# A change to a kernel

A Trainium2 kernel in raw Bass. Each change is traced through the code before it is run; then its result is given, and at the end why.

## The inputs

From the reference program:

~~~python
kernel_name = 'mk_gnn_resnorm_d1_gnn_r8_a9337d'
_drawn_inputs = setup_inputs
def setup_inputs(seed: int=0):
    np.random.seed(seed)
    _w = jnp.asarray
    def _rec_inputs():
        import jax
        import jax.numpy as jnp
        _gk = jax.random.key(seed)
        x = -0.000202 + 1 * jax.random.normal(jax.random.fold_in(_gk, 1), (12500, 64), jnp.float32)
        _s = jax.random.randint(jax.random.fold_in(_gk, 2), (100000,), 0, 12500, jnp.int32)
        _d = jax.random.randint(jax.random.fold_in(_gk, 3), (100000,), 0, 12500, jnp.int32)
        _loop = jnp.arange(12500, dtype=jnp.int32)
        src = jnp.concatenate([_s, _d, _loop])
        dst = jnp.concatenate([_d, _s, _loop])
        _o = jnp.argsort(dst, stable=True)
        src = src[_o]
        dst = dst[_o]
        edge_attr_16 = -5.3897e-05 + 0.999841 * jax.random.normal(jax.random.fold_in(_gk, 11), (212500, 16), jnp.float32)
        return (x, src, dst, edge_attr_16)
    x, src, dst, edge_attr_16 = _rec_inputs()
    def _L0_gnn_setup():
        import jax, jax.numpy as jnp
        import numpy as np
        N, E, D, ED, H, O = (12500, 200000, 64, 16, 64, 64)
        key = jax.random.key(seed)
        ks = jax.random.split(key, 8)
        fan_in = 2 * D + ED
        s = 1.0 / np.sqrt(fan_in)
        return {'x': jax.random.normal(ks[0], (N, D), dtype=jnp.float32), 'edge_attr': jax.random.normal(ks[1], (E, ED), dtype=jnp.float32), 'edge_index': jax.random.randint(ks[2], (2, E), 0, N, dtype=jnp.int32), 'W1': jax.random.normal(ks[3], (fan_in, H), dtype=jnp.float32) * s, 'b1': jnp.zeros((H,), dtype=jnp.float32), 'W2': jax.random.normal(ks[4], (2 * H + ED, H), dtype=jnp.float32) * s, 'b2': jnp.zeros((H,), dtype=jnp.float32), 'W3': jax.random.normal(ks[5], (2 * H + ED, O), dtype=jnp.float32) * s, 'b3': jnp.zeros((O,), dtype=jnp.float32)}
    _L0_gnn_all = _L0_gnn_setup()
    _L0_gnn_in = {k: v for k, v in _L0_gnn_all.items() if k in ('W1', 'b1', 'W2', 'b2', 'W3', 'b3')}
    del _L0_gnn_all
    return {'x': x, 'src': src, 'dst': dst, 'edge_attr_16': edge_attr_16, 'L0_gnn_W1': _L0_gnn_in['W1'], 'L0_gnn_b1': _L0_gnn_in['b1'], 'L0_gnn_W2': _L0_gnn_in['W2'], 'L0_gnn_b2': _L0_gnn_in['b2'], 'L0_gnn_W3': _L0_gnn_in['W3'], 'L0_gnn_b3': _L0_gnn_in['b3']}
def setup_inputs(seed=0):
    import zlib
    import numpy as np
    out = dict(_drawn_inputs(seed))
    spreads = {'L0_gnn_b1': (0.0, 0.1), 'L0_gnn_b2': (0.0, 0.577), 'L0_gnn_b3': (0.0, 0.8)}
    factors = {}
    for name, (base, spread) in spreads.items():
        noise = np.random.default_rng([zlib.crc32(name.encode()), seed]).standard_normal(out[name].shape)
        drawn = base * np.exp(spread * noise) if base else spread * noise
        out[name] = jnp.asarray(drawn.astype(out[name].dtype))
    for name, factor in factors.items():
        out[name] = (out[name] * factor).astype(out[name].dtype)
    return out
~~~

## The kernel

This version passes the check below. Parts that the changes do not touch are left out, as marked.

~~~python
import concourse.bass as bass
from concourse import mybir
from contextlib import ExitStack
def gnn_kernel(nc, x, src, dst, edge_attr, weights, out):
    fp32 = mybir.dt.float32
    bf16 = mybir.dt.bfloat16
    fp16 = mybir.dt.float16
    i32 = mybir.dt.int32
    ALU = mybir.AluOpType
    ACT = mybir.ActivationFunctionType
    X = mybir.AxisListType.X
    N, D = x.shape
    E, ED = edge_attr.shape
    P = nc.NUM_PARTITIONS
    LAYERS = len(weights)
    TILES = -(-N // P)
    NP = TILES * P
    NODE_REST = N - (TILES - 1) * P
    J = 11
    W = 11
    SLOTS = J * W
    GROUP = P * J
    RING = 4
    ALL_GROUPS = -(-E // GROUP)
    ROUNDS0 = -(-ALL_GROUPS // RING)
    GROUPS = ROUNDS0 * RING
    COUNTED = 75
    PER_ROUND = RING
    CROUNDS, CREST = divmod(COUNTED, PER_ROUND)
    ROUNDS = (ALL_GROUPS - COUNTED) // RING
    assert COUNTED + ROUNDS * RING == ALL_GROUPS and CREST and CROUNDS < ROUNDS
    assert ALL_GROUPS > P >= GROUPS - P
    LAST = ALL_GROUPS - 1
    REST = E - LAST * GROUP
    REST_P, REST_J = divmod(REST, J)
    S = D + ED + 1
    PARTS = 3
    THIRD = 34
    THIRDS = [range(0, THIRD), range(THIRD, 2 * THIRD), range(2 * THIRD, TILES)]
    BPER_ROUND = RING // 2
    BROUNDS, BREST = divmod(COUNTED, BPER_ROUND)
    assert BREST == 1 and BROUNDS < ROUNDS0
    PEELED = min(BROUNDS, ROUNDS0 - 2)
    BANK = 512
    KEYS = THIRD * W
    CRING = 4
    PLACED = [len(range(r, COUNTED * len(THIRDS), CRING)) for r in range(CRING)]
    BT = 7
    B = BT * P
    BATCHES = TILES // BT
    assert BATCHES * BT == TILES and KEYS <= BANK and SLOTS <= P
    KEYS_IN_BANK = BANK // COUNTED
    SHIFT = P.bit_length() - 1
    EPS = 1e-5
    CONSTS = 6 + 2 * LAYERS
    STEPS = 6
    DMA = 16
    USES = [0] + [ROUNDS0 + ROUNDS * n for n in range(LAYERS)]
    MAX_PAIRS = LAYERS * 2 * GROUPS * TILES
    feats = [x] + [nc.dram_tensor(f"feats_{n}", (NP, D), fp32).ap() for n in range(1, LAYERS)]
    counts = nc.dram_tensor("counts", (COUNTED, len(THIRDS), P, THIRD * SLOTS), bf16).ap()
    src_groups = src[0:LAST * GROUP].rearrange("(g p j) -> p g j", p=P, j=J)
# ... lines 63 to 65 left out
    with ctx:
        def sb(name, shape, dt=fp32):
            return ctx.enter_context(nc.sbuf_tensor(name, shape, dt))
        def pb(name, shape):
            return ctx.enter_context(nc.psum_tensor(name, shape, fp32))
        def sem(name):
            return ctx.enter_context(nc.semaphore(name))
        sums = sb("sums", [S, NP + P])
        rows = sb("rows", [P, RING, J, S])
        masks = sb("masks", [P, 2, J, P])
        src_all = sb("src_all", [P, GROUPS, J], i32)
        dst_rel = sb("dst_rel", [P, GROUPS, J])
        src_stage = sb("src_stage", [P, RING, J], i32)
# ... lines 79 to 88 left out
        parts = sb("parts", [P, TILES, PARTS, D], bf16)
        blocks_flat = sb("blocks", [P, CRING * THIRD * SLOTS], bf16)
        blocks = blocks_flat[:, :].rearrange("p (r t s) -> p r t s", r=CRING, t=THIRD)
# ... lines 92 to 101 left out
        wide_row = sb("wide_row", [1, COUNTED], i32)
        any_wide_f = sb("any_wide_f", [1, 1])
        any_wide = sb("any_wide", [1, 1], i32)
        slot_sums = sb("slot_sums", [SLOTS, D])
        h_rows = sb("h_rows", [P, 2, BT, D])
        h_turned = sb("h_turned", [D, 2, B])
        batch_sums = sb("batch_sums", [S, 2, B])
        z = sb("z", [P, BT, D])
        node_rows = sb("node_rows", [P, 2, BT, D])
        x_rows = sb("x_rows", [P, 2, BT, D])
        left = sb("left", [P, BT, D])
# ... lines 113 to 123 left out
        def early_list(n):
            return early[:, n * GROUP:(n + 1) * GROUP].rearrange("g (c e) -> g c e", c=J)
# ... lines 126 to 129 left out
        build = pb("build", [P, 4, BANK])
        turn_ps = pb("turn_ps", [P, BANK])
        iota_ps = pb("iota_ps", [P, BANK])
# ... lines 133 to 139 left out
        slots_ps = turn_ps[0:SLOTS, 0:PARTS * D]
        def per_node(v):
            return v[:, :].rearrange("p (t a) -> p t a", a=1).to_broadcast([P, BT, D])
# ... lines 143 to 155 left out
        src_staged = [sem(f"src_staged{s}") for s in range(RING)]
        rows_landed = [sem(f"rows_landed{s}") for s in range(RING)]
        rows_used = [sem(f"rows_used{s}") for s in range(RING)]
        attr_landed = [sem(f"attr_landed{s}") for s in range(RING)]
        attr_copied = [sem(f"attr_copied{s}") for s in range(RING)]
        masks_ready = sem("masks_ready")
# ... lines 162 to 165 left out
        chunk_kept = sem("chunk_kept")
# ... lines 167 to 169 left out
        block_used = [sem(f"block_used{r}") for r in range(CRING)]
        slots_summed = sem("slots_summed")
        slots_taken = sem("slots_taken")
        wide_staged = sem("wide_staged")
        wide_landed = sem("wide_landed")
        wide_used = sem("wide_used")
        layer_summed = sem("layer_summed")
        h_loaded = [sem(f"h_loaded{b}") for b in range(2)]
        x_loaded = [sem(f"x_loaded{b}") for b in range(2)]
# ... lines 179 to 195 left out
        def slots_building(i):
            return RING if i < BROUNDS else 2 * BREST if i == BROUNDS else 0
        def placed_before(layer, i, u):
            return i * (len(THIRDS) * PER_ROUND // CRING) + ((layer - 1) * PLACED[u % CRING] + u // CRING)
        block = ctx.enter_context(nc.Block())
        @block.sync
        def _(sp):
            sp.wait_ge(lists_cleared, 2)
# ... lines 204 to 211 left out
                sp.dma_start(held, edges[0:COUNTED * GROUP].rearrange("(g c e) -> g c e", c=J, e=P)
                             ).then_inc(chunks_loaded, DMA)
            def load_attr(i, s):
                g = i * RING + s
                if not isinstance(i, int) or g < LAST:
                    sp.dma_start(attr_stage[:, s, :], attr_groups[g, :, :]).then_inc(attr_landed[s], DMA)
                elif g == LAST:
                    sp.dma_start(attr_stage[0:REST_P, s, :],
                                 edge_attr[LAST * GROUP:LAST * GROUP + REST_P * J, :]
                                 .rearrange("(p j) c -> p (j c)", j=J)).then_inc(attr_landed[s], DMA)
                    sp.dma_start(attr_stage[REST_P:REST_P + 1, s, 0:REST_J * ED],
                                 edge_attr[E - REST_J:E, :].rearrange("(p j) c -> p (j c)", p=1)
                                 ).then_inc(attr_landed[s], DMA)
# ... lines 225 to 227 left out
                sp.dma_start(w_own[n][:, :], w[0:D, :]).then_inc(w_loaded, DMA)
                sp.dma_start(w_sum[n][0:D + ED, 0:D], w[D:2 * D + ED, :]).then_inc(w_loaded, DMA)
                sp.dma_start(w_sum[n][D + ED:S, 0:D], b.rearrange("(a d) -> a d", a=1)).then_inc(w_loaded, DMA)
            def store_counts(i, s):
                b = s // 2
                sp.wait_ge(chunk_kept, (i * RING + (s + 1)) * J)
                if s % 2 == 0:
                    sp.dma_start(counts[i * BPER_ROUND + b, 0:2, :, :].rearrange("u p c -> p u c"),
                                 blocks[:, 0:2, :, :].rearrange("p u t s -> p u (t s)")
                                 ).then_inc(two_thirds_stored, DMA)
                else:
                    sp.dma_start(counts[i * BPER_ROUND + b, 2, :, :],
                                 blocks[:, 2 + b, :, :].rearrange("p t s -> p (t s)")
                                 ).then_inc(third_stored[b], DMA)
            def first_round(i, building, more=True):
                for s in range(RING):
                    if more:
                        sp.wait_ge(attr_copied[s], i + 1)
                        load_attr(i + 1, s)
                    if s < building:
                        store_counts(i, s)
            with sp.Fori(0, PEELED) as i:
                first_round(i, RING)
            for i in range(PEELED, ROUNDS0):
                first_round(i, slots_building(i), i < ROUNDS0 - 1)
            def load_rows(table, into, loaded, batch, slot):
                last = isinstance(batch, int) and batch == BATCHES - 1
                count = NODE_REST if last and table is x else P
                sp.dma_start(into[:, slot, 0:BT - 1, :],
                             table[bass.ds(batch * B, (BT - 1) * P), :].rearrange("(t p) d -> p t d", p=P)
                             ).then_inc(loaded[slot], DMA)
                sp.dma_start(into[0:count, slot, BT - 1, :],
                             table[bass.ds(batch * B + (BT - 1) * P, count), :]).then_inc(loaded[slot], DMA)
            def store_out(batch, slot):
                last = isinstance(batch, int) and batch == BATCHES - 1
                count = NODE_REST if last else P
                sp.dma_start(out[bass.ds(batch * B, (BT - 1) * P), :].rearrange("(t p) d -> p t d", p=P),
                             node_rows[:, slot, 0:BT - 1, :]).then_inc(nodes_stored[slot], DMA)
                sp.dma_start(out[bass.ds(batch * B + (BT - 1) * P, count), :],
                             node_rows[0:count, slot, BT - 1, :]).then_inc(nodes_stored[slot], DMA)
# ... lines 268 to 290 left out
                    def load_blocks(i, count):
                        for u in range(len(THIRDS) * count):
                            r = u % CRING
                            sp.wait_ge(block_used[r], placed_before(layer, i, u) + 1)
                            sp.dma_start(blocks[:, r, :, :].rearrange("p t s -> p (t s)"),
                                         counts[i * PER_ROUND + u // len(THIRDS), u % len(THIRDS), :, :]
                                         ).then_inc(block_loaded[r], DMA)
# ... lines 298 to 314 left out
        def _(pool):
# ... lines 316 to 333 left out
            def gather(layer, s, landed):
                for j in range(J):
                    nc.gpsimd.indirect_dma_start(
                        rows[:, s, j, 0:D], None, feats[layer],
                        bass.IndirectOffsetOnAxis(ap=src_stage[:, s, j:j + 1], axis=0),
                    ).then_inc(landed, DMA)
            wides = pool.alloc_register("pool_wides")
            pool.reg_mov(wides, 0)
            for layer in range(LAYERS):
                if layer:
                    for slot in range(2):
                        pool.wait_ge(nodes_stored[slot], DMA * layer * BATCHES // 2)
                with pool.Fori(0, ROUNDS if layer else ROUNDS0) as i:
                    use = pool.compute_val(i + (USES[layer] + 1))
                    for s in range(RING):
                        pool.wait_ge(src_loaded, 3 * DMA)
                        pool.wait_ge(src_staged[s], use)
                        pool.wait_ge(rows_used[s], use)
                        gather(layer, s, rows_landed[s])
                if layer:
                    pool.wait_ge(lists_ready, 1)
                    pool.wait_ge(rows_used[0], USES[layer + 1] + 1)
                    some = pool.value_load(any_wide[0:1, 0:1], min_val=0, max_val=1)
                    with pool.If(some > 0):
                        with pool.Fori(0, COUNTED) as g:
                            is_wide = pool.value_load(wide_row[0:1, bass.ds(g, 1)], min_val=0, max_val=1)
                            with pool.If(is_wide > 0):
                                count = pool.snap(wides, min_val=0, max_val=LAYERS * COUNTED)
# ... lines 362 to 376 left out
        def _(act):
            for handed, count in handed_back["ACT"]:
                act.sem_inc(handed, count)
            def stage(layer, i, s, first_group):
                if layer or not isinstance(i, int) or i:
                    act.wait_ge(rows_landed[s], (i + USES[layer]) * (J * DMA))
                nc.scalar.copy(src_stage[:, s, :], src_all[:, i * RING + (first_group + s), :]).then_inc(src_staged[s], 1)
            def place_attr(i, s):
                g = i * RING + s
                static = isinstance(i, int)
                loads = i + 1 if not static or g < LAST else i + 2 if g == LAST else i
                act.wait_ge(attr_landed[s], loads * DMA)
                act.wait_ge(rows_used[s], i + 1)
                nc.scalar.copy(rows[:, s, :, D:D + ED],
                               attr_stage[:, s, :].rearrange("p (j c) -> p j c", c=ED)
                               ).then_inc(attr_copied[s], 1)
            def keep_counts(i, s):
                uses = i * BPER_ROUND + s // 2 if s % 2 == 0 else i
                if not isinstance(i, int) or uses:
                    act.wait_ge(two_thirds_stored if s % 2 == 0 else third_stored[s // 2], uses * DMA)
                for c in range(J):
                    act.wait_ge(chunk_built, i * (RING * J) + (s * J + c + 1))
                    bank = (s * J + c) % 2 * 2
                    if s % 2 == 0:
                        nc.scalar.copy(
                            blocks[:, 0:2, :, c * W:(c + 1) * W],
                            build[:, bank:bank + 2, 0:KEYS].rearrange("p b (t w) -> p b t w", w=W),
                        ).then_inc(chunk_kept, 1)
                    else:
                        nc.scalar.copy(
                            blocks[:, 2 + s // 2, :, c * W:(c + 1) * W],
                            build[:, bank, 0:KEYS].rearrange("p (t w) -> p t w", w=W),
                        ).then_inc(chunk_kept, 1)
            def first_round(i, building, more=True):
                for s in range(RING):
                    if s == 0:
                        stage(0, i, RING - 1, 0)
                    elif more:
                        stage(0, i + 1, s - 1, 0)
                    if s < RING - 1:
                        place_attr(i, s + 1)
                    elif more:
                        place_attr(i + 1, 0)
                    if s < building:
                        keep_counts(i, s)
            act.wait_ge(src_loaded, 3 * DMA)
            for s in range(RING - 1):
                stage(0, 0, s, 0)
            place_attr(0, 0)
            first_round(0, RING)
            with act.Fori(1, PEELED) as i:
# ... lines 428 to 430 left out
            def keep_h(layer, b, slot):
                act.wait_ge(h_in_psum, b + (layer * BATCHES + 1))
                act.wait_ge(conv_ready, b + (layer * BATCHES + 1))
                nc.scalar.copy(batch_sums[:, slot, :], sums[:, bass.ds(b * B, B)]).then_inc(sums_kept, 1)
                nc.scalar.copy(h_turned[:, slot, :], turn_h_ps[0:D, 0:B]).then_inc(h_kept, 1)
# ... lines 436 to 447 left out
                                         scale=1.0 / D).then_inc(std_ready, 1)
            for layer in range(LAYERS):
                if layer:
                    with act.Fori(0, ROUNDS) as i:
                        for s in range(RING):
                            stage(layer, i, s, COUNTED)
                keep_h(layer, 0, 0)
                if layer == 0:
                    for slot in range(2):
# ... lines 457 to 463 left out
        def _(dve):
            steps = [0]
            def ordered(ins):
                ins.then_inc(dve_step, 1)
                steps[0] += 1
                dve.wait_ge(dve_step, steps[0])
            for handed, count in handed_back["DVE"]:
                dve.sem_inc(handed, count)
            nc.vector.memset(src_all[:, LAST:GROUPS, :], 0).then_inc(lists_cleared, 1)
            nc.vector.memset(dst_all[:, LAST:GROUPS, :], NP - 1).then_inc(lists_cleared, 1)
            nc.vector.memset(rows[:, :, :, S - 1:S], 1.0)
            nc.vector.memset(eps[:, :], EPS)
            nc.vector.memset(zeros[:, :], 0.0)
            nc.vector.memset(blank[:, :], 0.0)
            ordered(nc.vector.memset(sums[:, :], 0.0))
# ... lines 479 to 528 left out
                last = nc.vector.tensor_copy(some_keys, build[:, q, 0:some_keys.shape[1]])
            last.then_inc(lists_ready, 1)
            dve.wait_ge(lists_ready, 1)
            pairs = dve.alloc_register("dve_pairs")
            before = dve.alloc_register("dve_before")
            slot_pairs = dve.alloc_register("dve_slot_pairs")
            dve.reg_mov(pairs, 0)
# ... lines 536 to 538 left out
            def take_part(layer, k, node):
                width = D if layer else S
                dve.wait_ge(part_ready, k + 1)
                dve.wait_ge(part_taken, k + 1)
                here = sums[0:width, bass.ds(node, P)]
                return nc.vector.tensor_tensor(here, part[0:width, (k + 1) % 2, 0:P], here, ALU.add)
            def load_spans(regs, g, count):
                dve.load(regs[0:2 * count], span[0:1, bass.ds(g, count), :])
            def mask_pairs(layer, span_of_group, make_mask, between=None):
                node_reg, windows_reg = span_of_group
                windows = dve.snap(windows_reg, min_val=1, max_val=TILES)
                def mask_pair(w):
                    k = dve.snap(pairs, min_val=0, max_val=MAX_PAIRS)
                    make_mask(k, w).then_inc(masks_ready, 1)
                    take_part(layer, k, dve.snap(before, min_val=0, max_val=NP - 1)).then_inc(part_taken, 1)
                    dve.reg_add(before, node_reg, 0)
                    dve.reg_add(node_reg, node_reg, P)
                    dve.reg_add(pairs, pairs, 1)
                mask_pair(0)
                if between:
                    between()
                with dve.If(windows > 1):
                    with dve.Fori(1, windows) as w:
                        mask_pair(w)
            def mask_group(layer, g, span, between=None):
                def make_mask(k, w):
                    return nc.vector.scalar_tensor_tensor(
                        out=masks[:, k % 2, :, :],
                        in0=dst_rel[:, g, :].rearrange("p (j a) -> p j a", a=1).to_broadcast([P, J, P]),
                        scalar=window_base[:, bass.ds(w, 1)],
                        in1=iota.rearrange("p (a n) -> p a n", a=1).to_broadcast([P, J, P]),
                        op0=ALU.subtract, op1=ALU.is_equal)
                mask_pairs(layer, span, make_mask, between)
            def mask_slots(layer, i, s, span):
                g = i * PER_ROUND + s
                dve.wait_ge(slots_summed, i * PER_ROUND + ((layer - 1) * COUNTED + s + 1))
                dve.wait_ge(part_ready, dve.snap(slot_pairs, min_val=0, max_val=MAX_PAIRS) + 1)
                nc.vector.tensor_reduce(slot_sums[:, :], slots_ps.rearrange("p (k d) -> p d k", k=PARTS),
                                        axis=X, op=ALU.add).then_inc(slots_taken, 1)
                def make_mask(k, w):
                    return nc.vector.scalar_tensor_tensor(
                        out=masks[0:SLOTS, k % 2, 0, :],
                        in0=slot_node[:, bass.ds(g, 1)].to_broadcast([SLOTS, P]),
                        scalar=window_base[0:SLOTS, bass.ds(w, 1)],
                        in1=iota[0:SLOTS, :], op0=ALU.subtract, op1=ALU.is_equal)
                mask_pairs(layer, span, make_mask)
                dve.reg_add(slot_pairs, pairs, 0)
            def make_onehots(i, s):
                g = i * BPER_ROUND + s // 2
                first, width = (0, 2 * KEYS) if s % 2 == 0 else (2 * KEYS, KEYS)
                for c in range(J):
                    n = s * J + c
                    turn = n % 2
                    if not isinstance(i, int) or i or n >= 2:
                        dve.wait_ge(chunk_built, i * (RING * J) + (n - 1))
                    nc.vector.tensor_scalar(is_low[:, turn, :], from_one[:, 0:P], keys[:, 1, c, bass.ds(g, 1)],
                                            None, ALU.is_equal)
                    nc.vector.tensor_scalar(is_key[:, turn, 0:width], from_one[:, first:first + width],
                                            keys[:, 0, c, bass.ds(g, 1)], None,
                                            ALU.is_equal).then_inc(onehots_ready, 1)
            def node_batch(layer, i, slot):
                done = layer * BATCHES
                n = 2 * i + slot
                def ordered_step(ins, step):
                    ins.then_inc(node_step, 1)
                    dve.wait_ge(node_step, n * STEPS + (done * STEPS + step))
# ... lines 605 to 617 left out
                    ordered_step(nc.vector.tensor_copy(to[1], left[:, :, :]), 5)
                    ordered_step(nc.vector.tensor_tensor(to[2], left[:, :, :], to[1], ALU.subtract), 6)
                else:
                    dve.wait_ge(x_loaded[slot], (i + 1) * 2 * DMA)
                    ordered_step(nc.vector.tensor_tensor(z[:, :, :], z[:, :, :], x_rows[:, slot, :, :], ALU.add), 3)
                    ordered_step(nc.vector.tensor_reduce(mean[:, :], z[:, :, :], axis=X, op=ALU.add), 4)
                    ordered_step(nc.vector.scalar_tensor_tensor(
# ... lines 625 to 634 left out
            for layer in range(LAYERS):
                ordered(nc.vector.memset(part[:, :, 0:P], 0.0))
                dve.reg_mov(before, 0)
                if layer:
                    dve.wait_ge(sums_cleared, layer * BATCHES)
                def groups_of_round(i, counted):
                    first_group = COUNTED if layer else 0
                    load_spans(span_regs, i * RING + first_group, RING)
                    if layer and counted:
                        load_spans(slot_span_regs, i * PER_ROUND, counted)
                    for s in range(RING):
                        between = (lambda: make_onehots(i, s)) if layer == 0 and s < counted else None
                        mask_group(layer, i * RING + (s + first_group), span_regs[2 * s:2 * s + 2], between)
                        if layer and s < counted:
                            mask_slots(layer, i, s, slot_span_regs[2 * s:2 * s + 2])
                if layer == 0:
                    groups_of_round(0, RING)
                    with dve.Fori(1, PEELED) as i:
                        groups_of_round(i, RING)
# ... lines 654 to 658 left out
                    groups_of_round(CROUNDS, CREST)
                    for i in range(CROUNDS + 1, ROUNDS):
                        groups_of_round(i, 0)
                if layer:
                    some = dve.value_load(any_wide[0:1, 0:1], min_val=0, max_val=1)
                    with dve.If(some > 0):
                        with dve.Fori(0, COUNTED) as g:
                            is_wide = dve.value_load(wide_row[0:1, bass.ds(g, 1)], min_val=0, max_val=1)
                            with dve.If(is_wide > 0):
                                load_spans(span_regs, g, 1)
# ... lines 669 to 675 left out
        def _(pe):
# ... lines 677 to 711 left out
            def load_spans(regs, g, count):
                pe.load(regs[0:2 * count], span[0:1, bass.ds(g, count), :])
            def mark(layer):
                spare = build[0:1, 3, BANK - 1:BANK] if layer else turn_ps[0:1, BANK - 1:BANK]
                return nc.tensor.matmul(spare, blank[:, :], blank[:, :], start=True, stop=True)
            def sum_pair(width, operands, between=None):
                k = pe.snap(pairs, min_val=0, max_val=MAX_PAIRS)
                pe.wait_ge(masks_ready, k + 1)
                pe.wait_ge(part_taken, k + 1)
                products = operands(k % 2)
                for j, (values, rhs) in enumerate(products):
                    mm = nc.tensor.matmul(part[0:width, k % 2, 0:P], values, rhs,
                                          start=(j == 0), stop=(j == len(products) - 1))
                    if j == len(products) - 1:
                        mm.then_inc(part_ready, 1)
                    if between:
                        between(j)
                pe.reg_add(pairs, pairs, 1)
            def sum_pairs(windows_reg, width, operands, between=None):
                windows = pe.snap(windows_reg, min_val=1, max_val=TILES)
                sum_pair(width, operands, between)
                with pe.If(windows > 1):
                    with pe.Fori(1, windows):
                        sum_pair(width, operands)
            def sum_rows(layer, windows_reg, s, between=None):
                width = D if layer else S
                sum_pairs(windows_reg, width, lambda turn: [(rows[:, s, j, 0:width], masks[:, turn, j, :]) for j in range(J)],
                          between)
            def sum_slots(windows_reg):
                sum_pairs(windows_reg, D, lambda turn: [(slot_sums[:, :], masks[0:SLOTS, turn, 0, :])])
            def build_counts(i, s):
                def build_chunk(c):
                    n = s * J + c
                    turn = n % 2
                    pe.wait_ge(onehots_ready, i * (RING * J) + (n + 1))
                    if not isinstance(i, int) or i or n >= 2:
                        pe.wait_ge(chunk_kept, i * (RING * J) + (n - 1))
                    for q in range(2 - s % 2):
                        last = nc.tensor.matmul(build[:, 2 * turn + q, 0:KEYS], is_low[:, turn, :],
                                                is_key[:, turn, q * KEYS:(q + 1) * KEYS],
                                                start=True, stop=True)
                    last.then_inc(chunk_built, 1)
                return build_chunk
            def apply_counts(layer, i, s):
                pe.wait_ge(slots_taken, i * PER_ROUND + ((layer - 1) * COUNTED + s + 1))
                for third, tiles in enumerate(THIRDS):
                    u = len(THIRDS) * s + third
                    r = u % CRING
                    pe.wait_ge(block_loaded[r], (placed_before(layer, i, u) + 1) * DMA)
                    for t in tiles:
                        last = nc.tensor.matmul(slots_ps, blocks[:, r, t - tiles[0], :],
                                                parts[:, t, :, :].rearrange("p k d -> p (k d)"),
                                                start=(t == 0), stop=(t == TILES - 1))
                    if t < TILES - 1:
                        last.then_inc(block_used[r], 1)
                last.then_inc(slots_summed, 1)
                mark(layer).then_inc(block_used[r], 1)
            def groups_of_round(layer, i, counted):
                load_spans(span_regs, i * RING + (COUNTED if layer else 0), RING)
                if layer and counted:
                    load_spans(slot_span_regs, i * PER_ROUND, counted)
                uses = pe.compute_val(i + (USES[layer] + 1))
                landed = pe.compute_val(uses * (J * DMA))
                for s in range(RING):
                    if layer and s < counted:
                        apply_counts(layer, i, s)
                    pe.wait_ge(lists_ready, 1)
                    pe.wait_ge(rows_landed[s], landed)
                    if layer == 0:
                        pe.wait_ge(attr_copied[s], uses)
                    between = build_counts(i, s) if layer == 0 and s < counted else None
                    sum_rows(layer, span_regs[2 * s + 1], s, between)
                    mark(layer).then_inc(rows_used[s], 1)
                    if layer and s < counted:
                        sum_slots(slot_span_regs[2 * s + 1])
            for layer in range(LAYERS):
                if layer == 0:
                    groups_of_round(0, 0, RING)
# ... lines 790 to 797 left out
                    groups_of_round(layer, CROUNDS, CREST)
                    for i in range(CROUNDS + 1, ROUNDS):
                        groups_of_round(layer, i, 0)
                if layer:
                    some = pe.value_load(any_wide[0:1, 0:1], min_val=0, max_val=1)
                    with pe.If(some > 0):
                        with pe.Fori(0, COUNTED) as g:
                            is_wide = pe.value_load(wide_row[0:1, bass.ds(g, 1)], min_val=0, max_val=1)
                            with pe.If(is_wide > 0):
                                landed = pe.compute_val((pe.snap(wides, min_val=0, max_val=LAYERS * COUNTED) + 1) * (J * DMA))
# ... lines 808 to 813 left out
                def turn_h(b, loaded, slot):
                    kept = pe.compute_val(b + layer * BATCHES) if not isinstance(b, int) or b + layer else None
                    pe.wait_ge(consts_ready, CONSTS)
                    pe.wait_ge(h_loaded[slot], loaded)
                    if kept is not None:
                        pe.wait_ge(h_kept, kept)
                    for t in range(BT):
                        last = nc.tensor.transpose(turn_h_ps[0:D, t * P:(t + 1) * P], h_rows[:, slot, t, :],
                                                   ident[:, :])
                    last.then_inc(h_in_psum, 1)
# ... lines 824 to 846 left out
_INS = ["x", "src", "dst", "edge_attr_16", "L0_gnn_W1", "L0_gnn_b1", "L0_gnn_W2", "L0_gnn_b2",
        "L0_gnn_W3", "L0_gnn_b3"]
def kernel(**inputs):
# ... lines 850 to 855 left out
    for name in _INS:
        a = _np.ascontiguousarray(inputs[name])
        arrays[f"in_{name}"] = a
        aps[name] = nc.dram_tensor(f"in_{name}", a.shape, _mybir.dt.from_np(a.dtype), kind="ExternalInput").ap()
    out = nc.dram_tensor("out_0", inputs["x"].shape, _mybir.dt.float32, kind="ExternalOutput").ap()
# ... lines 861 to 865 left out
~~~

## The check

Each version is built for the chip and then run in the instruction-level simulator with its race detector on. The run must end, and the outputs must be finite and agree with the reference within bounds. A version can fail by a data race, a semaphore race, a deadlock, NaN or inf, wrong values, a read of memory that it has not written, or a refusal by the build. The simulator fills memory that was never written with NaN and refuses most reads of bytes that still belong to an earlier tile.

## Change 1, to the kernel above

~~~diff
--- before.py
+++ after.py
@@ -56,6 +56,9 @@
     STEPS = 6
     DMA = 16
     USES = [0] + [ROUNDS0 + ROUNDS * n for n in range(LAYERS)]
+    APPLIED = ROUNDS0
+    assert APPLIED * 2 == COUNTED + 1 and APPLIED * RING == GROUPS
+    SLOTS_BEFORE = [0, APPLIED, APPLIED + COUNTED]
     MAX_PAIRS = LAYERS * 2 * GROUPS * TILES
     feats = [x] + [nc.dram_tensor(f"feats_{n}", (NP, D), fp32).ap() for n in range(1, LAYERS)]
     counts = nc.dram_tensor("counts", (COUNTED, len(THIRDS), P, THIRD * SLOTS), bf16).ap()
@@ -102,7 +105,7 @@
         wide_row = sb("wide_row", [1, COUNTED], i32)
         any_wide_f = sb("any_wide_f", [1, 1])
         any_wide = sb("any_wide", [1, 1], i32)
-        slot_sums = sb("slot_sums", [SLOTS, D])
+        slot_sums = sb("slot_sums", [SLOTS, S])
         h_rows = sb("h_rows", [P, 2, BT, D])
         h_turned = sb("h_turned", [D, 2, B])
         batch_sums = sb("batch_sums", [S, 2, B])
@@ -170,6 +173,9 @@
         block_used = [sem(f"block_used{r}") for r in range(CRING)]
         slots_summed = sem("slots_summed")
         slots_taken = sem("slots_taken")
+        block_applied = sem("block_applied")
+        x_split = sem("x_split")
+        attr_cleared = sem("attr_cleared")
         wide_staged = sem("wide_staged")
         wide_landed = sem("wide_landed")
         wide_used = sem("wide_used")
@@ -197,6 +203,10 @@
             return RING if i < BROUNDS else 2 * BREST if i == BROUNDS else 0
         def placed_before(layer, i, u):
             return i * (len(THIRDS) * PER_ROUND // CRING) + ((layer - 1) * PLACED[u % CRING] + u // CRING)
+        def group_pairs(i):
+            return 2 * i, 2 * i + 2 * ROUNDS0
+        def group_of(layer, i, s):
+            return i * RING + (COUNTED + s) if layer else group_pairs(i)[s // 2] + s % 2
         block = ctx.enter_context(nc.Block())
         @block.sync
         def _(sp):
@@ -212,7 +222,7 @@
                 sp.dma_start(held, edges[0:COUNTED * GROUP].rearrange("(g c e) -> g c e", c=J, e=P)
                              ).then_inc(chunks_loaded, DMA)
             def load_attr(i, s):
-                g = i * RING + s
+                g = group_of(0, i, s)
                 if not isinstance(i, int) or g < LAST:
                     sp.dma_start(attr_stage[:, s, :], attr_groups[g, :, :]).then_inc(attr_landed[s], DMA)
                 elif g == LAST:
@@ -228,6 +238,18 @@
                 sp.dma_start(w_own[n][:, :], w[0:D, :]).then_inc(w_loaded, DMA)
                 sp.dma_start(w_sum[n][0:D + ED, 0:D], w[D:2 * D + ED, :]).then_inc(w_loaded, DMA)
                 sp.dma_start(w_sum[n][D + ED:S, 0:D], b.rearrange("(a d) -> a d", a=1)).then_inc(w_loaded, DMA)
+            def load_rows(table, into, loaded, batch, slot):
+                last = isinstance(batch, int) and batch == BATCHES - 1
+                count = NODE_REST if last and table is x else P
+                sp.dma_start(into[:, slot, 0:BT - 1, :],
+                             table[bass.ds(batch * B, (BT - 1) * P), :].rearrange("(t p) d -> p t d", p=P)
+                             ).then_inc(loaded[slot], DMA)
+                sp.dma_start(into[0:count, slot, BT - 1, :],
+                             table[bass.ds(batch * B + (BT - 1) * P, count), :]).then_inc(loaded[slot], DMA)
+            for b in range(BATCHES):
+                if b >= 2:
+                    sp.wait_ge(x_split, (b - 1) * 4)
+                load_rows(x, x_rows, x_loaded, b, b % 2)
             def store_counts(i, s):
                 b = s // 2
                 sp.wait_ge(chunk_kept, (i * RING + (s + 1)) * J)
@@ -250,14 +272,6 @@
                 first_round(i, RING)
             for i in range(PEELED, ROUNDS0):
                 first_round(i, slots_building(i), i < ROUNDS0 - 1)
-            def load_rows(table, into, loaded, batch, slot):
-                last = isinstance(batch, int) and batch == BATCHES - 1
-                count = NODE_REST if last and table is x else P
-                sp.dma_start(into[:, slot, 0:BT - 1, :],
-                             table[bass.ds(batch * B, (BT - 1) * P), :].rearrange("(t p) d -> p t d", p=P)
-                             ).then_inc(loaded[slot], DMA)
-                sp.dma_start(into[0:count, slot, BT - 1, :],
-                             table[bass.ds(batch * B + (BT - 1) * P, count), :]).then_inc(loaded[slot], DMA)
             def store_out(batch, slot):
                 last = isinstance(batch, int) and batch == BATCHES - 1
                 count = NODE_REST if last else P
@@ -337,6 +351,7 @@
                         rows[:, s, j, 0:D], None, feats[layer],
                         bass.IndirectOffsetOnAxis(ap=src_stage[:, s, j:j + 1], axis=0),
                     ).then_inc(landed, DMA)
+            pool.sem_inc(rows_landed[0], ROUNDS0 * J * DMA)
             wides = pool.alloc_register("pool_wides")
             pool.reg_mov(wides, 0)
             for layer in range(LAYERS):
@@ -345,17 +360,20 @@
                         pool.wait_ge(nodes_stored[slot], DMA * layer * BATCHES // 2)
                 with pool.Fori(0, ROUNDS if layer else ROUNDS0) as i:
                     use = pool.compute_val(i + (USES[layer] + 1))
-                    for s in range(RING):
+                    for s in range(0 if layer else 1, RING):
                         pool.wait_ge(src_loaded, 3 * DMA)
                         pool.wait_ge(src_staged[s], use)
                         pool.wait_ge(rows_used[s], use)
                         gather(layer, s, rows_landed[s])
-                if layer:
+                if True:
                     pool.wait_ge(lists_ready, 1)
                     pool.wait_ge(rows_used[0], USES[layer + 1] + 1)
+                    if layer == 0:
+                        nc.gpsimd.memset(rows[:, 0, :, D:S], 0.0).then_inc(attr_cleared, 1)
+                        pool.wait_ge(attr_cleared, 1)
                     some = pool.value_load(any_wide[0:1, 0:1], min_val=0, max_val=1)
                     with pool.If(some > 0):
-                        with pool.Fori(0, COUNTED) as g:
+                        with pool.Fori(0, COUNTED, 1 if layer else 2) as g:
                             is_wide = pool.value_load(wide_row[0:1, bass.ds(g, 1)], min_val=0, max_val=1)
                             with pool.If(is_wide > 0):
                                 count = pool.snap(wides, min_val=0, max_val=LAYERS * COUNTED)
@@ -377,12 +395,13 @@
         def _(act):
             for handed, count in handed_back["ACT"]:
                 act.sem_inc(handed, count)
-            def stage(layer, i, s, first_group):
+            act.sem_inc(src_staged[0], ROUNDS0)
+            def stage(layer, i, s):
                 if layer or not isinstance(i, int) or i:
                     act.wait_ge(rows_landed[s], (i + USES[layer]) * (J * DMA))
-                nc.scalar.copy(src_stage[:, s, :], src_all[:, i * RING + (first_group + s), :]).then_inc(src_staged[s], 1)
+                nc.scalar.copy(src_stage[:, s, :], src_all[:, group_of(layer, i, s), :]).then_inc(src_staged[s], 1)
             def place_attr(i, s):
-                g = i * RING + s
+                g = group_of(0, i, s)
                 static = isinstance(i, int)
                 loads = i + 1 if not static or g < LAST else i + 2 if g == LAST else i
                 act.wait_ge(attr_landed[s], loads * DMA)
@@ -394,6 +413,10 @@
                 uses = i * BPER_ROUND + s // 2 if s % 2 == 0 else i
                 if not isinstance(i, int) or uses:
                     act.wait_ge(two_thirds_stored if s % 2 == 0 else third_stored[s // 2], uses * DMA)
+                if s == 2:
+                    act.wait_ge(block_applied, i * 2 + 1)
+                elif s == 1 and (not isinstance(i, int) or i):
+                    act.wait_ge(block_applied, i * 2)
                 for c in range(J):
                     act.wait_ge(chunk_built, i * (RING * J) + (s * J + c + 1))
                     bank = (s * J + c) % 2 * 2
@@ -410,9 +433,9 @@
             def first_round(i, building, more=True):
                 for s in range(RING):
                     if s == 0:
-                        stage(0, i, RING - 1, 0)
-                    elif more:
-                        stage(0, i + 1, s - 1, 0)
+                        stage(0, i, RING - 1)
+                    elif more and s > 1:
+                        stage(0, i + 1, s - 1)
                     if s < RING - 1:
                         place_attr(i, s + 1)
                     elif more:
@@ -420,8 +443,8 @@
                     if s < building:
                         keep_counts(i, s)
             act.wait_ge(src_loaded, 3 * DMA)
-            for s in range(RING - 1):
-                stage(0, 0, s, 0)
+            for s in range(1, RING - 1):
+                stage(0, 0, s)
             place_attr(0, 0)
             first_round(0, RING)
             with act.Fori(1, PEELED) as i:
@@ -450,7 +473,7 @@
                 if layer:
                     with act.Fori(0, ROUNDS) as i:
                         for s in range(RING):
-                            stage(layer, i, s, COUNTED)
+                            stage(layer, i, s)
                 keep_h(layer, 0, 0)
                 if layer == 0:
                     for slot in range(2):
@@ -472,6 +495,8 @@
             nc.vector.memset(src_all[:, LAST:GROUPS, :], 0).then_inc(lists_cleared, 1)
             nc.vector.memset(dst_all[:, LAST:GROUPS, :], NP - 1).then_inc(lists_cleared, 1)
             nc.vector.memset(rows[:, :, :, S - 1:S], 1.0)
+            nc.vector.memset(rows[:, 0, :, 0:D], 0.0)
+            nc.vector.memset(slot_sums[:, :], 0.0)
             nc.vector.memset(eps[:, :], EPS)
             nc.vector.memset(zeros[:, :], 0.0)
             nc.vector.memset(blank[:, :], 0.0)
@@ -529,6 +554,17 @@
                 last = nc.vector.tensor_copy(some_keys, build[:, q, 0:some_keys.shape[1]])
             last.then_inc(lists_ready, 1)
             dve.wait_ge(lists_ready, 1)
+            for b in range(BATCHES):
+                h = x_rows[:, b % 2, :, :]
+                to = [parts[:, b * BT:(b + 1) * BT, k, :] for k in range(PARTS)]
+                dve.wait_ge(x_loaded[b % 2], (b // 2 + 1) * 2 * DMA)
+                for n, split in enumerate((
+                        lambda: nc.vector.tensor_copy(to[0], h),
+                        lambda: nc.vector.tensor_tensor(left[:, :, :], h, to[0], ALU.subtract),
+                        lambda: nc.vector.tensor_copy(to[1], left[:, :, :]),
+                        lambda: nc.vector.tensor_tensor(to[2], left[:, :, :], to[1], ALU.subtract))):
+                    split().then_inc(x_split, 1)
+                    dve.wait_ge(x_split, b * 4 + n + 1)
             pairs = dve.alloc_register("dve_pairs")
             before = dve.alloc_register("dve_before")
             slot_pairs = dve.alloc_register("dve_slot_pairs")
@@ -570,10 +606,11 @@
                         op0=ALU.subtract, op1=ALU.is_equal)
                 mask_pairs(layer, span, make_mask, between)
             def mask_slots(layer, i, s, span):
-                g = i * PER_ROUND + s
-                dve.wait_ge(slots_summed, i * PER_ROUND + ((layer - 1) * COUNTED + s + 1))
+                g = i * PER_ROUND + s if layer else 2 * i
+                before_it = SLOTS_BEFORE[layer] + (i * PER_ROUND + s if layer else i)
+                dve.wait_ge(slots_summed, before_it + 1)
                 dve.wait_ge(part_ready, dve.snap(slot_pairs, min_val=0, max_val=MAX_PAIRS) + 1)
-                nc.vector.tensor_reduce(slot_sums[:, :], slots_ps.rearrange("p (k d) -> p d k", k=PARTS),
+                nc.vector.tensor_reduce(slot_sums[:, 0:D], slots_ps.rearrange("p (k d) -> p d k", k=PARTS),
                                         axis=X, op=ALU.add).then_inc(slots_taken, 1)
                 def make_mask(k, w):
                     return nc.vector.scalar_tensor_tensor(
@@ -618,7 +655,7 @@
                     ordered_step(nc.vector.tensor_copy(to[1], left[:, :, :]), 5)
                     ordered_step(nc.vector.tensor_tensor(to[2], left[:, :, :], to[1], ALU.subtract), 6)
                 else:
-                    dve.wait_ge(x_loaded[slot], (i + 1) * 2 * DMA)
+                    dve.wait_ge(x_loaded[slot], (i + (BATCHES // 2 + 1)) * 2 * DMA)
                     ordered_step(nc.vector.tensor_tensor(z[:, :, :], z[:, :, :], x_rows[:, slot, :, :], ALU.add), 3)
                     ordered_step(nc.vector.tensor_reduce(mean[:, :], z[:, :, :], axis=X, op=ALU.add), 4)
                     ordered_step(nc.vector.scalar_tensor_tensor(
@@ -638,15 +675,21 @@
                 if layer:
                     dve.wait_ge(sums_cleared, layer * BATCHES)
                 def groups_of_round(i, counted):
-                    first_group = COUNTED if layer else 0
-                    load_spans(span_regs, i * RING + first_group, RING)
+                    if layer:
+                        load_spans(span_regs, i * RING + COUNTED, RING)
+                    else:
+                        for half, g in enumerate(group_pairs(i)):
+                            load_spans(span_regs[half * RING:], g, RING // 2)
+                        load_spans(slot_span_regs, 2 * i, 1)
                     if layer and counted:
                         load_spans(slot_span_regs, i * PER_ROUND, counted)
                     for s in range(RING):
                         between = (lambda: make_onehots(i, s)) if layer == 0 and s < counted else None
-                        mask_group(layer, i * RING + (s + first_group), span_regs[2 * s:2 * s + 2], between)
+                        mask_group(layer, group_of(layer, i, s), span_regs[2 * s:2 * s + 2], between)
                         if layer and s < counted:
                             mask_slots(layer, i, s, slot_span_regs[2 * s:2 * s + 2])
+                    if layer == 0:
+                        mask_slots(layer, i, 0, slot_span_regs[0:2])
                 if layer == 0:
                     groups_of_round(0, RING)
                     with dve.Fori(1, PEELED) as i:
@@ -659,10 +702,10 @@
                     groups_of_round(CROUNDS, CREST)
                     for i in range(CROUNDS + 1, ROUNDS):
                         groups_of_round(i, 0)
-                if layer:
+                if True:
                     some = dve.value_load(any_wide[0:1, 0:1], min_val=0, max_val=1)
                     with dve.If(some > 0):
-                        with dve.Fori(0, COUNTED) as g:
+                        with dve.Fori(0, COUNTED, 1 if layer else 2) as g:
                             is_wide = dve.value_load(wide_row[0:1, bass.ds(g, 1)], min_val=0, max_val=1)
                             with dve.If(is_wide > 0):
                                 load_spans(span_regs, g, 1)
@@ -712,7 +755,7 @@
             def load_spans(regs, g, count):
                 pe.load(regs[0:2 * count], span[0:1, bass.ds(g, count), :])
             def mark(layer):
-                spare = build[0:1, 3, BANK - 1:BANK] if layer else turn_ps[0:1, BANK - 1:BANK]
+                spare = build[0:1, 3, BANK - 1:BANK] if layer else iota_ps[0:1, BANK - 1:BANK]
                 return nc.tensor.matmul(spare, blank[:, :], blank[:, :], start=True, stop=True)
             def sum_pair(width, operands, between=None):
                 k = pe.snap(pairs, min_val=0, max_val=MAX_PAIRS)
@@ -737,8 +780,9 @@
                 width = D if layer else S
                 sum_pairs(windows_reg, width, lambda turn: [(rows[:, s, j, 0:width], masks[:, turn, j, :]) for j in range(J)],
                           between)
-            def sum_slots(windows_reg):
-                sum_pairs(windows_reg, D, lambda turn: [(slot_sums[:, :], masks[0:SLOTS, turn, 0, :])])
+            def sum_slots(layer, windows_reg):
+                width = D if layer else S
+                sum_pairs(windows_reg, width, lambda turn: [(slot_sums[:, 0:width], masks[0:SLOTS, turn, 0, :])])
             def build_counts(i, s):
                 def build_chunk(c):
                     n = s * J + c
@@ -753,7 +797,7 @@
                     last.then_inc(chunk_built, 1)
                 return build_chunk
             def apply_counts(layer, i, s):
-                pe.wait_ge(slots_taken, i * PER_ROUND + ((layer - 1) * COUNTED + s + 1))
+                pe.wait_ge(slots_taken, i * PER_ROUND + (SLOTS_BEFORE[layer] + s + 1))
                 for third, tiles in enumerate(THIRDS):
                     u = len(THIRDS) * s + third
                     r = u % CRING
@@ -766,8 +810,28 @@
                         last.then_inc(block_used[r], 1)
                 last.then_inc(slots_summed, 1)
                 mark(layer).then_inc(block_used[r], 1)
+            def apply_built(i, thirds):
+                if 0 in thirds:
+                    pe.wait_ge(x_split, BATCHES * 4)
+                    pe.wait_ge(slots_taken, i + 1)
+                pe.wait_ge(chunk_kept, i * (RING * J) + (J if 0 in thirds else 2 * J))
+                for third in thirds:
+                    for t in THIRDS[third]:
+                        last = nc.tensor.matmul(slots_ps, blocks[:, third, t - THIRDS[third][0], :],
+                                                parts[:, t, :, :].rearrange("p k d -> p (k d)"),
+                                                start=(t == 0), stop=(t == TILES - 1))
+                if 0 in thirds:
+                    last.then_inc(block_applied, 1)
+                else:
+                    last.then_inc(slots_summed, 1)
+                    mark(0).then_inc(block_applied, 1)
             def groups_of_round(layer, i, counted):
-                load_spans(span_regs, i * RING + (COUNTED if layer else 0), RING)
+                if layer:
+                    load_spans(span_regs, i * RING + COUNTED, RING)
+                else:
+                    for half, g in enumerate(group_pairs(i)):
+                        load_spans(span_regs[half * RING:], g, RING // 2)
+                    load_spans(slot_span_regs, 2 * i, 1)
                 if layer and counted:
                     load_spans(slot_span_regs, i * PER_ROUND, counted)
                 uses = pe.compute_val(i + (USES[layer] + 1))
@@ -783,7 +847,11 @@
                     sum_rows(layer, span_regs[2 * s + 1], s, between)
                     mark(layer).then_inc(rows_used[s], 1)
                     if layer and s < counted:
-                        sum_slots(slot_span_regs[2 * s + 1])
+                        sum_slots(layer, slot_span_regs[2 * s + 1])
+                    if layer == 0 and s in (1, 2):
+                        apply_built(i, (0, 1) if s == 1 else (2,))
+                if layer == 0:
+                    sum_slots(layer, slot_span_regs[1])
             for layer in range(LAYERS):
                 if layer == 0:
                     groups_of_round(0, 0, RING)
@@ -798,10 +866,10 @@
                     groups_of_round(layer, CROUNDS, CREST)
                     for i in range(CROUNDS + 1, ROUNDS):
                         groups_of_round(layer, i, 0)
-                if layer:
+                if True:
                     some = pe.value_load(any_wide[0:1, 0:1], min_val=0, max_val=1)
                     with pe.If(some > 0):
-                        with pe.Fori(0, COUNTED) as g:
+                        with pe.Fori(0, COUNTED, 1 if layer else 2) as g:
                             is_wide = pe.value_load(wide_row[0:1, bass.ds(g, 1)], min_val=0, max_val=1)
                             with pe.If(is_wide > 0):
                                 landed = pe.compute_val((pe.snap(wides, min_val=0, max_val=LAYERS * COUNTED) + 1) * (J * DMA))
~~~

### Trace

**1. The hunks in order.**
- Constants `APPLIED`, `SLOTS_BEFORE`.
- `slot_sums` widened to S columns.
- New semaphores `block_applied`, `x_split`, `attr_cleared`.
- `group_pairs`/`group_of` remap layer-0 groups; `load_attr` uses the remap.
- `load_rows` moves up; SP loads all of x through `x_rows` (`x_loaded`, `x_split`).
- Pool pre-increments `rows_landed[0]`, skips slot 0 in layer 0, clears `rows[:, 0, :, D:S]`, and runs the wide loop with step 2.
- ACT pre-increments `src_staged[0]`, skips staging slot 0; `keep_counts` waits on `block_applied`.
- DVE zeroes `rows[:, 0, :, 0:D]` and `slot_sums`, splits x into `parts` via `left`; new `mask_slots` counts, `x_loaded` offset, spans, wide loop.
- PE: `mark(0)` moves from `turn_ps` to `iota_ps`; `sum_slots` width; `apply_built` (`blocks`, `slots_ps`); spans; wide loop.

**2. Numbers.** GROUP=1408, ALL_GROUPS=151, ROUNDS0=38, GROUPS=152, LAST=150, ROUNDS=19, BROUNDS=37, PEELED=36, TILES=98, NODE_REST=84, BATCHES=14, S=81, USES=[0,38,57,76]. The new assert reads 76==76 and 152==152, so it holds. `SLOTS_BEFORE`=[0,38,113].

**3. Remap.** Round 0 takes groups 0,1,76,77; round 20 takes 40,41,116,117; round 37 takes 74,75,150,151. All of 0..151 appear once. LAST falls at i=37, s=2, a static round, since the SP loop loads at most round 36 (groups up to 149). `place_attr` waits 39·16 there, matching 37 single loads plus two. Slot 0 holds the even groups 0..74, all below COUNTED.

**4. The x split.** Can SP overwrite `x_rows` early? Batch b waits `x_split >= (b-1)*4`: for b=2 that is 4, the last step of batch 0; for b=13 it is 48, the end of batch 11. DVE waits 32, 64, … 224 per slot, always both DMAs. Batch 13 loads only 84 rows of tile 6; rows 84..127 of slot 1 still hold batch 11's finite data, so nothing unwritten is read. Seven loads per slot give the offset `BATCHES // 2 + 1` = 8 for i=0, which agrees. Each DVE step waits on its predecessor, which orders `left`. All operands are SBUF.

**5. `rows_landed[0]`.** Pool adds 38·11·16 = 6688 at once. PE waits 176, 352, … 6688 in layer 0; one increment meets them all, and the next increments come from layer 1's gather behind `rows_used[0] >= 39`. The zeros PE reads come from a DVE memset issued ahead of `lists_ready`, on which PE waits. The Trainium skill, "DMA: Bandwidth & Descriptors", says that a DMA's semaphore must be 0 at its first DMA use. Here it stands at 6688 when layer 1 first gathers into slot 0. That is a possible fault, met only in layer 1. `src_staged[0]` at 38 plus ACT's first layer-1 stage gives the 39 that Pool waits for.

**6. `blocks` and `block_applied`.** `keep_counts(i,0)` fills blocks 0,1 and `keep_counts(i,1)` fills block 2 for group 2i. `apply_built` waits `chunk_kept` 44i+11, then 44i+22; round 37 builds two slots and reaches 1628+22. `keep_counts(i,2)` rewrites blocks 0,1 behind `block_applied >= 2i+1`, posted by the last matmul of thirds 0,1. `keep_counts(i,1)` waits 2i, posted by the mark after third 2 of round i-1. Is there a cycle? PE posts 2i+1 before it builds the chunks of s=2, so ACT is released in time.

**7. `slots_ps`.** The group runs t=0..67 after s=1 and t=68..97 after s=2, `start` only at t=0. A `mark` lies between the halves, which is why it had to leave `turn_ps`. `slots_taken >= i+1` needs one handed-back count, as the old first wait `s + 1` did; layer 1 then waits 39 = 38+1. `slot_sums[:, D:S]` is zeroed by the new memset before `sum_slots` reads width S, so attributes and the ones column are not counted twice.

**8. The new home of `mark(0)`.** It is now `matmul(iota_ps[0:1, 511:512], blank, blank, start=True, stop=True)`. `iota_ps` is `[P, BANK]` fp32, exactly one bank, and the write lands in quadrant 0. Who else touches that bank? `make_mask` reads `in1=iota` on all 128 partitions for every pair. The line that binds `iota` is left out (lines 133 to 139, directly after `iota_ps`). The printed lines do show that `build`, `turn_ps` and `iota_ps` take six banks and the two turns of `part` fit the rest. They also show that the old `mark` switched between `turn_ps` and `build` by layer, each time to a bank DVE was not then reading, and never used `iota_ps`. This evidence points to `iota` living in `iota_ps`, though it is not the binding line itself.

**9. Is the mark ordered against DVE's reads of `iota`?** Run round 0.
- DVE: mask k=0, `masks_ready`→1; `take_part(0)` waits `part_ready >= 1`. That is likely a handed-back count, since `take_part(0)` reads turn (k+1)%2, which PE's pair 0 does not write. The one-hots follow, then mask k=1 with no wait in front of it.
- PE: pair 0 waits `masks_ready >= 1`, runs 11 matmuls, and issues `mark(0)` with no further wait if the group has one window.
- The mark is ordered after mask 0 only. Mask 1 is ordered after `chunk_built >= 9` in `make_onehots` (c=10 waits n-1), an increment that precedes the mark.
- Nothing orders the mark with mask 1 in either direction. `rows_used` goes to Pool and ACT, and `block_applied` to ACT, never to DVE.
- With two windows the same holds one pair later: mask k+1 depends on `part_ready` of pair k-1, not on the mark after pair k.

The Trainium skill, "PSUM — Partial Sum Buffer", states that a TensorE write and a VectorE read in the same bank and quadrant collide even at disjoint columns. Column 511 therefore gives no protection. The unordered pair recurs at five marks in each of 38 rounds, starting at round 0, s=0.

**10. Remaining places.** Pool's memset of `rows[:, 0, :, D:S]` waits `rows_used[0] >= 39`, which follows PE's last read and, through `attr_copied`, ACT's last write; `attr_cleared` puts it before any wide gather. Later layers read width D only. The wide-loop bodies and the waits before layer 1's `load_blocks` and the last layer's `x_rows` loads are left out. `slot_sums` grows by 68 bytes per partition.

**11. Weighing.** Counts, the remap and the `block_applied` hand-over close. The mark in `iota_ps` has no semaphore path to or from DVE's mask builds, whatever the schedule, and it arises in the first round of layer 0. It rests on `iota` residing in that bank, which the printed lines indicate without showing. The non-zero semaphore at first DMA use ranks second, being later and only possible. The forecast is a PSUM bank conflict reported as a data race.

Verdict before the run: it fails with a data race (chance of passing: 17 in 100).

### Result

The version failed with a data race.

~~~text
PsumBankConflict: PSUM bank conflict (core 0): PE WRITE(iota_ps) and the earlier DVE READ(iota_ps) both use PSUM bank 7, partitions 0-31, and nothing orders them: the earlier instruction is DVE instruction #126 and engine PE is only synchronized with DVE instructions through #125.
Prior Instruction I-2647 : DVE TensorScalarPtr out=[dt.float32@masks_set:R[DVE_tmp_2645][[2816, 128], [1, 1408]]] in=[dt.float32@dst_rel_set+11:[[1672, 128], [1, 11], [0, 128]], dt.float32@window_base_set:[[98, 128], [1, 1]], dt.float32@iota_ps_set:[[512, 128], [0, 11], [1, 128]]] op0=AluOpType.subtract reverse0=False op1=AluOpType.is_equal reverse1=False apply_transpose=False is_tensor_scalar_addr=False is_scalar_tensor_tensor=True is_tensor_tensor_scan=False negate_second_output=False  update:S[masks_ready]++1
Current Instruction I-8964 :  PE Matmult out=[dt.float32@iota_ps_set+511:[[512, 1], [1, 1]]] in=[dt.bfloat16@blank_set:[[1, 128], [1, 1]], dt.bfloat16@blank_set:[[1, 128], [1, 1]]] start_tensor_calc=True stop_tensor_calc=True tile_size=(128, 32) tile_position=(0, 0)  update:S[rows_used0]++1
~~~

## Trying a fix

Steps 8 and 9 found this: `mark(0)` posts `rows_used0` from `iota_ps`, bank 7, while DVE's #126 reads `iota` there and PE knows DVE only through #125. Layer 0 needs that read elsewhere; SBUF `left`, idle after the x split, serves both `make_mask` forms without new space.

~~~diff
--- before.py
+++ after.py
@@ -597,4 +597,7 @@
                     with dve.Fori(1, windows) as w:
                         mask_pair(w)
+            iota_copy = left[:, 0:P // D, :].rearrange("p t d -> p (t d)")
+            def iota_of(layer):
+                return iota if layer else iota_copy
             def mask_group(layer, g, span, between=None):
                 def make_mask(k, w):
@@ -603,5 +606,5 @@
                         in0=dst_rel[:, g, :].rearrange("p (j a) -> p j a", a=1).to_broadcast([P, J, P]),
                         scalar=window_base[:, bass.ds(w, 1)],
-                        in1=iota.rearrange("p (a n) -> p a n", a=1).to_broadcast([P, J, P]),
+                        in1=iota_of(layer).rearrange("p (a n) -> p a n", a=1).to_broadcast([P, J, P]),
                         op0=ALU.subtract, op1=ALU.is_equal)
                 mask_pairs(layer, span, make_mask, between)
@@ -618,5 +621,5 @@
                         in0=slot_node[:, bass.ds(g, 1)].to_broadcast([SLOTS, P]),
                         scalar=window_base[0:SLOTS, bass.ds(w, 1)],
-                        in1=iota[0:SLOTS, :], op0=ALU.subtract, op1=ALU.is_equal)
+                        in1=iota_of(layer)[0:SLOTS, :], op0=ALU.subtract, op1=ALU.is_equal)
                 mask_pairs(layer, span, make_mask)
                 dve.reg_add(slot_pairs, pairs, 0)
@@ -671,4 +674,6 @@
                                             ALU.mult).then_inc(nodes_ready, 1)
             for layer in range(LAYERS):
+                if layer == 0:
+                    ordered(nc.vector.tensor_copy(iota_copy, iota_ps[:, 0:P]))
                 ordered(nc.vector.memset(part[:, :, 0:P], 0.0))
                 dve.reg_mov(before, 0)
~~~

The copy completes before mask 0, so PE's wait on `masks_ready` orders it before the first mark, and layer 0 masks then read no PSUM. The node batches overwrite `left` only after those masks, and layer 1 returns to `iota` after them. No allocation grows. The risks are a left-out use of `left` or `iota_ps` during layer 0, and a second fault in the new slot counts or the pre-incremented `rows_landed[0]`. Chance of passing: 74 in 100.

The patched version stopped with an error in the simulator.

~~~text
RuntimeError: Attempt to update semaphore #117 rows_landed0 in software dma but it must start at 0 and instead its value is 6688
~~~

### A second try, on top of the first

The bank conflict no longer shows; another fault that it hid now does. Step 5 of the trace named it. `pool.sem_inc(rows_landed[0], ROUNDS0 * J * DMA)` puts 38 * 11 * 16 = 6688 into `rows_landed0`. Layer 0 skips slot 0 in Pool's loop, so layer 1's `gather` is that semaphore's first software DMA and finds 6688 instead of 0. The repair has to keep the semaphore at 0 and give its waiters the real count. PE skips the wait for slot 0 in layer 0, where `lists_ready` already orders the zeroed rows. Later layers of PE and ACT's `stage` subtract the 38 uses without a gather. `src_staged[0]` is raised only by ACT compute instructions, so its advance count stays.

~~~diff
--- before.py
+++ after.py
@@ -352,5 +352,4 @@
                         bass.IndirectOffsetOnAxis(ap=src_stage[:, s, j:j + 1], axis=0),
                     ).then_inc(landed, DMA)
-            pool.sem_inc(rows_landed[0], ROUNDS0 * J * DMA)
             wides = pool.alloc_register("pool_wides")
             pool.reg_mov(wides, 0)
@@ -399,5 +398,5 @@
             def stage(layer, i, s):
                 if layer or not isinstance(i, int) or i:
-                    act.wait_ge(rows_landed[s], (i + USES[layer]) * (J * DMA))
+                    act.wait_ge(rows_landed[s], (i + (USES[layer] - (0 if s else ROUNDS0))) * (J * DMA))
                 nc.scalar.copy(src_stage[:, s, :], src_all[:, group_of(layer, i, s), :]).then_inc(src_staged[s], 1)
             def place_attr(i, s):
@@ -846,5 +845,8 @@
                         apply_counts(layer, i, s)
                     pe.wait_ge(lists_ready, 1)
-                    pe.wait_ge(rows_landed[s], landed)
+                    if s:
+                        pe.wait_ge(rows_landed[s], landed)
+                    elif layer:
+                        pe.wait_ge(rows_landed[s], (i + (USES[layer] + 1 - ROUNDS0)) * (J * DMA))
                     if layer == 0:
                         pe.wait_ge(attr_copied[s], uses)
~~~

The first slot 0 gather now meets 0. In layer 1, PE waits 176 to 3344 and ACT waits 0 to 3168; layer 2 continues from 3520 and 3344, so every threshold equals gathers issued. ACT's threshold of 0 is safe because its layer 0 node work precedes it. A left-out wait on `rows_landed[0]` with the old count would deadlock, and a later fault in layers 1 or 2 may still be hidden. Chance of passing: 80 in 100.

The patched version passed the check.

The run confirms the two repairs together, on the simulator; the patched version was not run on a chip. It cures both faults and adds one DVE copy, keeping the change's layer 0 counts. "Layer 0 needs that read elsewhere" is too narrow: moving the mark to a bank and quadrant that no other engine uses unordered with it would also serve. The old `turn_ps` is not such a place, because the mark's `start=True` would clear the written-bits of partitions 0-31 between the two halves of the `slots_ps` group. "idle after the x split" leans on left-out lines. "raised only by ACT compute instructions" is false: `act.sem_inc(src_staged[0], ROUNDS0)` raises it too.

## Why change 1 failed

The first rule comes from the message and agrees with the Trainium skill, "PSUM — Partial Sum Buffer": two engines in one bank and quadrant collide even at disjoint columns, so column 511 against columns 0..127 protects nothing. On a chip an overlap would raise `PSUM_COLLISION` and can corrupt the mask (not run). The same reads were safe in the original because `mark` wrote `turn_ps` or `build`.

The second rule comes from the second message and agrees with the Trainium skill, "DMA: Bandwidth & Descriptors": a semaphore must be 0 at its first use in a software DMA. An advance count that only satisfies waits breaks it, even where each threshold adds up. In the original, layer 0 gathered into slot 0 as well, so DMAs alone brought the semaphore to the count that layer 1 expects.

The trace in hindsight. Step 9 decided the first fault and named the reported pair: round 0's first mark against group 1's mask. Step 5 raised the second as a possible fault met in layer 1, and the second run confirmed it. Three phrases are false.
- Step 8, "on all 128 partitions for every pair": the slot pairs' `make_mask` reads `iota[0:SLOTS, :]`, which is 121 partitions. Quadrant 0 is still among them, so the conflict stands.
- Step 9, "runs 11 matmuls, and issues `mark(0)` with no further wait": `build_chunk` adds 22 matmuls and waits on `onehots_ready` up to 11 and `chunk_kept` up to 9. None of these reaches mask 1.
- Step 11, "no semaphore path to or from DVE's mask builds": `masks_ready` orders the mark after mask 0; the next mask is unordered.

Step 8 inferred the left-out binding of `iota`, which the message confirms; its placement of `part` was a guess. The handed-back counts in steps 7 and 9 rested on left-out lines.

To carry over. When a dummy matmul used only to post a semaphore is moved to another PSUM tensor, list every VectorE or ScalarE access to that bank and quadrant, read-only constants included, and find the wait that orders each one with the matmul. A spare column gives no separation. When a loop stops issuing a software DMA, lower its waiters' thresholds; do not raise the DMA's semaphore by hand before its first use.
